# A change to a kernel

A Trainium2 kernel in Tile for eight cores. Each change is traced through the code before it is run; then its result is given, and at the end why.

## The inputs

From the reference program:

~~~python
kernel_name = 'mk_seq_preln_d1_jaxref_r8_59a183'
~~~

The reference program's inputs, by name, type and shape, before any split over the cores:

~~~text
L0_attn_x: bfloat16 [8, 512, 128]
L0_attn_qkv_w: bfloat16 [128, 16, 192]
L0_attn_qkv_b: bfloat16 [16, 192]
L0_attn_out_w: bfloat16 [16, 64, 128]
L0_attn_out_b: bfloat16 [128]
L0_ffn_Wqkv: bfloat16 [6, 128, 3072]
L0_ffn_q_scale: bfloat16 [6, 64]
L0_ffn_k_scale: bfloat16 [6, 64]
L0_ffn_Wo: bfloat16 [6, 1024, 128]
L0_ffn_ln_g: bfloat16 [6, 128]
L0_ffn_ln_b: bfloat16 [6, 128]
L0_ffn_W1: bfloat16 [6, 128, 682]
L0_ffn_b1: bfloat16 [6, 682]
L0_ffn_W2: bfloat16 [6, 341, 128]
L0_ffn_b2: bfloat16 [6, 128]
~~~

## The kernel

This version passes the check below. Lines that stand in the diff are not repeated here, as marked.

~~~python
import numpy as np
import ml_dtypes
from concourse import mybir
import concourse.bass as bass
A = mybir.AluOpType
F = mybir.ActivationFunctionType
BF = mybir.dt.bfloat16
F32 = mybir.dt.float32
NEG = -1.0e30
DEPTH = 6
EXPSET = "natural_log_exp_and_others"
def input_shard_spec():
    return {"L0_attn_x": (("core_a", "core_b", "hbm"), None, None)}
def _consts():
    half = np.arange(0, 64, 2, dtype=np.float64)
    inv_freq = 1.0 / 10000.0 ** (half / 64)
    base = (half + 0.4 * 64) / (1.4 * 64)
    def rot(pos, expo):
        m = np.zeros((64, 64))
        c, s = np.cos(pos * inv_freq), np.sin(pos * inv_freq)
        sc = base**expo
        i = np.arange(32)
        m[i, i] = c * sc
        m[i + 32, i] = -s * sc
        m[i + 32, i + 32] = c * sc
        m[i, i + 32] = s * sc
        return m
    rq = np.stack([rot(p, p / 16.0) for p in range(64)], 1)
    rk = np.stack([rot(p, -p / 16.0) for p in range(64)], 1)
    one = np.concatenate([rk, rq], 1)
    rope = np.zeros((128, 128, 128))
    rope[0:64, :, 0:64] = one
    rope[64:128, :, 64:128] = one
    rope = rope.reshape(128, -1)
    r64 = np.kron(np.eye(2), rot(-64, 4.0))
    ident = np.eye(128)
    p = np.arange(128)
    pk = p % 32
    c = np.arange(32)
    own = np.where(c[None] >= pk[:, None], 0.0, NEG)
    nxt = np.where(c[None] <= pk[:, None], 0.0, NEG)
# ... lines 42 to 61 stand in the diff
    for k, v in parts.items():
        offs[k] = (o, v.shape[1])
        o += v.shape[1]
        cols.append(v)
    b16 = ml_dtypes.bfloat16
    return np.concatenate(cols, 1).astype(b16), offs, rope.astype(b16), np.eye(128, dtype=np.float32)
def kernel(tc, ins, outs):
    nc = tc.nc
    mm = nc.tensor.matmul
    act = nc.scalar.activation
    V = nc.vector
    cst_np, offs, rope_np, idf_np = _consts()
    cst_d = nc.inline_tensor(cst_np, name="cst_tab")
    rope_d = nc.inline_tensor(rope_np, name="rope_tab")
    idf_d = nc.inline_tensor(idf_np, name="idf_tab")
    import contextlib
    with contextlib.ExitStack() as es:
        wp = es.enter_context(tc.sbuf_pool(name="wp", bufs=1))
        sm = es.enter_context(tc.sbuf_pool(name="sm", bufs=2))
        ps = es.enter_context(tc.psum_pool(name="ps", bufs=4))
        def pst(shape, H, dt=F32):
# ... lines 83 to 90 stand in the diff
        def C(k):
# ... lines 92 to 119 stand in the diff
            o += n
        for nm in ("L0_ffn_q_scale", "L0_ffn_k_scale"):
            for _ in range(2):
                nc.sync.dma_start(out=rows[:, o : o + 64], in_=ins[nm][:, :])
                o += 64
        idf = wp.tile([128, 128], F32, name="idf")
        nc.sync.dma_start(out=idf[:], in_=idf_d[:, :])
        ropes = wp.tile([128, 128, 128], BF, name="ropes")
        nc.sync.dma_start(out=ropes[:].rearrange("p a b -> p (a b)"), in_=rope_d[:, :])
        tset = nc.scalar.preload_act_table_set(EXPSET)
        epsc = wp.tile([128, 1], F32, name="epsc")
        V.memset(epsc[:], 1e-5)
# ... lines 132 to 137 stand in the diff
        cols = wp.tile([128, 11, 6], F32, name="cols")
        V.memset(cols[:], 0.0)
        for i, (o, n) in enumerate(segs):
            nc.tensor.transpose(pcols[0:n, i, 0:6], rows[0:6, o : o + n], ident[0:6, 0:6])
        for i, (o, n) in enumerate(segs):
            if n == 85:
                V.tensor_copy(cols[0:n, i, :], pcols[0:n, i, 0:6])
        for lo, hi in ((0, 2), (3, 5), (6, 11)):
            V.tensor_copy(cols[:, lo:hi, :], pcols[:, lo:hi, 0:6])
        pcol0 = pst([128, 3, 8], 1, BF)
        for c in range(3):
            nc.tensor.transpose(pcol0[:, c, :], b0r[:, c].rearrange("b t d -> b (t d)"), ident[0:8, 0:8])
        b0 = wp.tile([128, 3, 8], F32, name="b0")
        V.tensor_copy(b0[:], pcol0[:])
        b0v = wp.tile([128, 8], BF, name="b0v")
        V.tensor_copy(b0v[:], pcol0[:, 2, :])
        pob = bank(1)
        for b in range(8):
# ... lines 156 to 172 stand in the diff
            tc.add_manual_dep(later.ins, earlier.ins.name,
                              mybir.DependencyInfo(mybir.DependencyClass.NoSync, mybir.DependencyReason.SCHED_ONLY),
                              reason="row tiles of one PSUM bank")
        last_gelu = [None]
        def exp_tables():
            w = nc.scalar.preload_act_table_set(EXPSET)
            if last_gelu[0] is not None:
                nosync(w, last_gelu[0])
            return w
        def norm_av(pav, nh, h0, otile, rslot):
            V.reciprocal(rslot[:, h0 : h0 + nh], pav[:, 0:nh, 64])
            V.tensor_tensor(
                out=otile[:, h0 : h0 + nh, :], in0=pav[:, 0:nh, 0:64],
                in1=rslot[:, h0 : h0 + nh].unsqueeze(2).to_broadcast([128, nh, 64]), op=A.mult)
        HG = ((0, 6), (6, 5), (11, 5))
        def to_ot(otile, ot, off, H):
            pt = pst([128, 8, 128], H, BF)
            of = otile[:].rearrange("p h d -> p (h d)")
# ... lines 191 to 300 stand in the diff
            wo_l = sb.tile([128, 8, 128], BF, name="wo")
            nc.sync.dma_start(out=wo_l[:], in_=ins["L0_ffn_Wo"][l].rearrange("(b p) e -> p b e", p=128))
            w1_l = sb.tile([128, 682], BF, name="w1")
            nc.sync.dma_start(out=w1_l[:], in_=ins["L0_ffn_W1"][l])
# ... lines 305 to 312 stand in the diff
            b1p = sb.tile([128, 6], F32, name="b1p")
            for i in range(6):
                o, n = segs[i]
                mm(pb1[0:n, i : i + 1], lhsT=w1_l[:, o : o + n], rhs=lnb[:], start=True, stop=True, skip_group_check=True)
# ... lines 317 to 330 stand in the diff
                for i in range(4):
                    pp = pst([128, 2, 256], H)
                    for j in range(2):
                        o = 1024 * w + 256 * i + 128 * j
                        mm(pp[:, j], lhsT=wqkv[l][:, o : o + 128], rhs=xsv, start=True, stop=True)
                    act(sq[:, 2 * i : 2 * i + 2, :], pp[:], F.Square)
                    dst, sc = qk[w][:, 2 * i : 2 * i + 2, :], cols[:, 9 + w, l : l + 1]
                    if i == 3:
                        act(dst, pp[:], F.Copy, scale=sc)
                    else:
                        V.tensor_scalar(out=dst, in0=pp[:], scalar1=sc, scalar2=None, op0=A.mult)
                    yield 0.66
            for w in (1, 0):
                sq = sqs[w]
                pss = bank(H)
                for i in range(8):
                    for g in range(4):
                        mm(pss[32 * g : 32 * g + 32, 0:64], lhsT=C("sel")[:, 32 * i : 32 * i + 32],
                           rhs=sq[:, i, 64 * g : 64 * g + 64], start=(i == 0), stop=(i == 7),
                           tile_position=(0, 32 * g), skip_group_check=True)
                rn = sb.tile([128, 64], F32, name=f"rn{w}_{H}", bufs=1)
                V.tensor_scalar(out=rn[:], in0=pss[:, 0:64], scalar1=1e-24, scalar2=None, op0=A.max)
# ... lines 353 to 358 stand in the diff
                    pp = bank(H)
                    mm(pp[:], lhsT=xs[:, 1 + 128 * tb : 129 + 128 * tb],
                       rhs=wqkv[l][:, 2048 + 512 * hv : 2048 + 512 * hv + 512], start=True, stop=True)
                    act(va[tb][:, 8 * hv : 8 * hv + 8, 0:64], pp[:].rearrange("p (h d) -> p h d", d=64), F.Copy)
                    yield 0.48
                nc.sync.dma_start(out=vs[tb][32:128], in_=va[tb][0:96])
                if tb:
                    nc.sync.dma_start(out=vs[tb][0:32], in_=va[tb - 1][96:128])
            qa = sb.tile([128, 8, 256], BF, name=f"qa_{H}", bufs=1)
            kh = kx[:, :, 4 * H : 4 * H + 4, :]
# ... lines 369 to 380 stand in the diff
                dv = kh[:, :, :, 32:96] if w == 1 else qa[:].rearrange("p b (m s) -> p b m s", s=64)
                pp = pst([128, 32, 16], H)
                for pi in range(16):
                    P = 16 * j + pi
                    mm(pp[:, :, pi], lhsT=ropes[:, 64 * (1 - w) + P, :], rhs=src[:, :, P], start=True, stop=True,
                       skip_group_check=True)
                V.tensor_tensor(out=dv[:, :, :, 16 * j : 16 * j + 16], in0=pp[:].rearrange("p (b m) s -> p b m s", m=4),
                                in1=rv[:, :, 16 * j : 16 * j + 16].rearrange("p (b m) s -> p b m s", m=4), op=A.mult)
            for g in range(4):
                bcast(1, g)
                yield 0.48
            for j in range(4):
                rope(1, j)
                bcast(0, j)
                yield 0.6
            rope(0, 0)
            yield 0.6
            nch = 4 - H
            for i in range(2):
                pp = pst([128, 4, 4, 32], H)
                mm(pp[:, :, 0:nch, :], lhsT=C("r64"), rhs=kh[:, 4 * i : 4 * i + 4, 0:nch, 64:96], start=True, stop=True)
                act(kx[:, 4 * i : 4 * i + 4, 4 * H + 1 : 4 * H + 1 + nch, 0:32], pp[:, :, 0:nch, :], F.Copy)
                yield 0.48
                rope(0, 1 + i)
                yield 0.6
            rope(0, 3)
            yield 0.6
            pt_ = []
            for kb in range(2):
                pr = sb.tile([128, 2, 8, 64], BF, name=f"pr{kb}_{H}", bufs=1)
# ... lines 411 to 418 stand in the diff
                        c0, r1 = 32 * (g % 2), 64 * (g // 2)
                        for hh in range(2):
                            r = 64 * hh
# ... lines 422 to 427 stand in the diff
            HS[l, H] = pt_
        def back(l, H):
# ... lines 430 to 439 stand in the diff
                P, tb = pt_[kb], 2 * H + kb
                pavs = []
                for h0, nh in HG:
                    pav = pst([128, 6, 65], H)
                    pavs.append(pav)
                    for hi in range(nh):
                        h = h0 + hi
                        for g in range(4):
                            c0, r = 32 * (g % 2), 64 * (g // 2)
                            vv = va if g % 2 else vs
                            mm(pav[32 * g : 32 * g + 32, hi, :], lhsT=P[r : r + 64, h % 2, h // 2, c0 : c0 + 32],
                               rhs=vv[tb][r : r + 64, h, 0:65], start=(hi == 0), stop=True,
                               tile_position=(r, 32 * g), skip_group_check=True)
                yield 0.8
                for (h0, nh), pav in zip(HG, pavs):
                    norm_av(pav, nh, h0, ob, rall[:, l, 2 * H + kb])
                    yield 0.8
                to_ot(ob, ot, 128 * kb, H)
                yield 1.5
            py = bank(H)
            for b in range(8):
                mm(py[:, 0:256], lhsT=wo_l[:, b, :], rhs=ot[:, b, :], start=(b == 0), stop=(b == 7))
            ys = xsb[l % 2]
            V.tensor_tensor(out=ys[64:128, 2 + t0 : 258 + t0], in0=py[64:128, 0:256], in1=xr[64:128, t0 : t0 + 256], op=A.add)
            V.tensor_tensor(out=ys[0:64, 1 + t0 : 257 + t0], in0=py[0:64, 0:256], in1=xr[0:64, t0 : t0 + 256], op=A.add)
            V.tensor_tensor(out=x2[:, t0 : t0 + 256], in0=py[:, 0:256], in1=xr[:, t0 : t0 + 256], op=A.add)
            yield 1.8
            ysv = ys[:, 1 + t0 : 1 + t0 + 256]
            pm = bank(H)
            mm(pm[:, 0:256], lhsT=C("cent"), rhs=ysv, start=True, stop=True)
            xq = sb.tile([128, 256], BF, name=f"xq_{H}", bufs=1)
            act(xq[:], pm[:, 0:256], F.Square)
            pv = bank(H)
            mm(pv[:, 0:256], lhsT=C("ones"), rhs=xq[:], start=True, stop=True)
            rs = sb.tile([128, 256], F32, name=f"rs_{H}", bufs=1)
            act(rs[:], pv[:, 0:256], F.Ln, bias=epsc[:])
            rsb = sb.tile([128, 256], F32, name=f"rsb_{H}", bufs=1)
            act(rsb[:], rs[:], F.Exp, scale=-0.5)
            yield 1.8
            xg = sb.tile([128, 256], BF, name=f"xg_{H}", bufs=1)
            V.tensor_tensor(out=xg[:], in0=pm[:, 0:256], in1=rsb[:], op=A.mult)
            yield 0.6
            hs = []
            for c in range(3):
                pg = bank(H)
                for j, i in ((0, 3 + c), (1, c)):
                    o, n = segs[i]
                    mm(pg[0:n, 256 * j : 256 * j + 256], lhsT=w1g[:, o : o + n], rhs=xg[:], start=True, stop=True,
                       skip_group_check=True)
                gl = sb.tile([128, 256], BF, name=f"gl_{H}", bufs=3)
                hc = sb.tile([128, 256], BF, name=f"hc{c}_{H}", bufs=1)
                last_gelu[0] = act(gl[0:n, :], pg[0:n, 0:256], F.Gelu, bias=b1p[0:n, 3 + c : 4 + c])
                V.scalar_tensor_tensor(out=hc[0:n, :], in0=pg[0:n, 256:512], scalar=b1p[0:n, c : c + 1], in1=gl[0:n, :],
                                       op0=A.add, op1=A.mult)
                hs.append((hc, n))
            tsets[l, H] = exp_tables()
            po = bank(H)
            for c, (hc, n) in enumerate(hs):
                mm(po[:, 0:256], lhsT=w2_l[0:n, c, :], rhs=hc[0:n, :], start=(c == 0), stop=(c == 2))
            if l + 1 < DEPTH:
                xn_ = xsa[(l + 1) % 2]
                for lo in (64, 0):
                    o = 1 + lo // 64 + t0
                    V.scalar_tensor_tensor(out=xn_[lo : lo + 64, o : o + 256], in0=po[lo : lo + 64, 0:256],
                                           scalar=cols[lo : lo + 64, 8, l : l + 1],
# ... lines 505 to 512 stand in the diff
                try:
# ... lines 514 to 531 stand in the diff
        V.tensor_tensor(out=mine[:], in0=pf[:], in1=x1[:].rearrange("p a b -> p (a b)"), op=A.add)
        with tc.collective(replica_groups=[list(range(8))], shared_outs=[every[:]], sems=1) as cc:
            (recv,) = cc.sems
            cc.remote_dma_broadcast_einops(every[:], mine[:], remote_sem=recv, repeat="R p f -> S p R f")
            cc.wait_inc(recv, 16, acquire=[every[:]])
        for r in range(8):
            nc.sync.dma_start(out=outs[0][r].rearrange("(b p) e -> p b e", p=128),
                              in_=every[:, r, :].rearrange("p (b e) -> p b e", e=128))
~~~

## The check

Each version is built for the chip and then run in the instruction-level simulator with its race detector on. The run must end, and the outputs must be finite and agree with the reference within bounds. A version can fail by a data race, a semaphore race, a deadlock, NaN or inf, wrong values, a read of memory that it has not written, or a refusal by the build. The simulator fills memory that was never written with NaN and refuses most reads of bytes that still belong to an earlier tile. Tile gives a tile its slot at its first write; tiles of one tag take their slots in the order in which the code first writes them, while other ready work may be reordered; a deadlock over slots is found when the kernel is built.

## Change 1, to the kernel above

~~~diff
--- before.py
+++ after.py
@@ -42,20 +42,19 @@
     m64 = np.tile(np.where((p % 64 < 32)[:, None], nxt, own), (1, 2))
     m64z = m64.copy()
     m64z[0:32, 0:32] = NEG
-    mask8 = np.tile(m64, (1, 8))
-    maskz = np.tile(m64z, (1, 8))
     mask0 = np.where(p[None] >= p[:, None], 0.0, NEG)
     sel = np.zeros((128, 8, 32))
-    selt = np.zeros((128, 4, 8, 128))
+    selt = np.zeros((128, 8, 128))
+    gm = (p[:, None] // 32 == np.arange(4)[None]) * 1.0
     for i in range(8):
         for hh in range(2):
             h = 2 * i + hh
             sel[64 * hh : 64 * hh + 64, i, h] = 1.0
             for g in range(4):
-                selt[32 * g + h, g, i, 64 * hh : 64 * hh + 64] = 1.0
+                selt[32 * g + h, i, 64 * hh : 64 * hh + 64] = 1.0
     ones = np.full((128, 128), 1.0 / 128)
     parts = dict(
-        ident=ident, mask0=mask0, ones=ones, cent=np.eye(128) - ones, r64=r64, mask8=mask8, maskz=maskz,
+        ident=ident, mask0=mask0, ones=ones, cent=np.eye(128) - ones, r64=r64, m64=m64, m64z=m64z, gm=gm,
         sel=sel.reshape(128, -1), selt=selt.reshape(128, -1),
     )
     offs, cols, o = {}, [], 0
@@ -83,8 +82,7 @@
             return ps.tile(shape, dt, name=f"p{H}", tag=f"p{H}")
         def bank(H):
             return pst([128, 512], H)
-        l0_cm = tc.sbuf_pool(name="l0", bufs=1)
-        l0 = l0_cm.__enter__()
+        sb = es.enter_context(tc.sbuf_pool(name="sb", bufs=2))
         x_tok = wp.tile([128, 4, 128], BF, name="x_tok")
         nc.sync.dma_start(out=x_tok[:], in_=ins["L0_attn_x"].rearrange("o (b p) e -> p (o b) e", p=128))
         cst = wp.tile([128, cst_np.shape[1]], BF, name="cst")
@@ -92,28 +90,32 @@
             o, n = offs[k]
             return cst[:, o : o + n]
         ident = C("ident")
-        w0 = l0.tile([128, 3, 1024], BF, name="w0")
-        def load_w0(c):
-            nc.sync.dma_start(out=w0[:, c].rearrange("p (h d) -> p h d", d=64),
+        def load_w0(w0, c):
+            nc.sync.dma_start(out=w0[:, 1024 * c : 1024 * c + 1024].rearrange("p (h d) -> p h d", d=64),
                               in_=ins["L0_attn_qkv_w"][:, :, 64 * c : 64 * c + 64])
-        b0r = l0.tile([8, 3, 2, 64], BF, name="b0r")
-        load_w0(0)
+        def load_wo0(wo0):
+            nc.sync.dma_start(
+                out=wo0[:], in_=ins["L0_attn_out_w"].rearrange("(b t) d e -> (t d) b e", t=2)
+            )
+        w0 = sb.tile([128, 3072], BF, name="wqkv")
+        b0r_ = sb.tile([128, 8, 256], BF, name="sq0_0", bufs=1)
+        b0r = b0r_[0:8, 0:2].rearrange("p b t -> p (b t)")[:, 0:384].rearrange("p (c b d) -> p c b d", b=2, d=64)
+        load_w0(w0, 0)
         for c in range(3):
             nc.sync.dma_start(
                 out=b0r[:, c],
                 in_=ins["L0_attn_qkv_b"].rearrange("(b t) (c d) -> b c t d", t=2, c=3)[:, c],
             )
         nc.sync.dma_start(out=cst[:, 0:512], in_=cst_d[:, 0:512])
-        load_w0(1)
-        load_w0(2)
+        load_w0(w0, 1)
+        load_w0(w0, 2)
         nc.sync.dma_start(out=cst[:, 512:], in_=cst_d[:, 512:])
-        wo0 = l0.tile([128, 8, 128], BF, name="wo0")
-        nc.sync.dma_start(
-            out=wo0[:], in_=ins["L0_attn_out_w"].rearrange("(b t) d e -> (t d) b e", t=2)
-        )
-        ob_row = l0.tile([1, 128], BF, name="ob_row")
+        wo0 = sb.tile([128, 8, 128], BF, name="wo")
+        load_wo0(wo0)
+        ob_row = wp.tile([1, 128], BF, name="ob_row")
         nc.sync.dma_start(out=ob_row[:], in_=ins["L0_attn_out_b"].rearrange("(o e) -> o e", o=1))
-        rows = l0.tile([6, 682 + 3 * 128 + 4 * 64], BF, name="rows")
+        rows_ = sb.tile([128, 8, 256], BF, name="qk0_0", bufs=1)
+        rows = rows_[0:6].rearrange("p b t -> p (b t)")
         o = 0
         for nm, n in (("L0_ffn_b1", 682), ("L0_ffn_ln_g", 128), ("L0_ffn_ln_b", 128), ("L0_ffn_b2", 128)):
             nc.sync.dma_start(out=rows[:, o : o + n], in_=ins[nm][:, :])
@@ -132,6 +134,21 @@
         ones1 = wp.tile([1, 128], BF, name="ones1")
         V.memset(ones1[:], 1.0)
         rall = wp.tile([128, 7, 4, 16], F32, name="rall")
+        x1 = wp.tile([128, 4, 128], F32, name="x1")
+        xfin = wp.tile([128, 512], F32, name="xfin")
+        kx = wp.tile([128, 8, 8, 96], BF, name="kx")
+        nc.gpsimd.memset(kx[:, :, 0, 0:32], 0.0)
+        va = [wp.tile([128, 16, 66], BF, name=f"va{i}") for i in range(4)]
+        vs = [wp.tile([128, 16, 66], BF, name=f"vs{i}") for i in range(4)]
+        for t in va + vs:
+            nc.gpsimd.memset(t[:, :, 64:66], 1.0)
+        nc.gpsimd.memset(vs[0][0:32], 0.0)
+        def shift_bufs(nm):
+            t = wp.tile([128, 514], BF, name=nm)
+            nc.gpsimd.memset(t[64:128, 1:2], 0.0)
+            return t
+        xsa = [shift_bufs(f"xsa{i}") for i in range(2)]
+        xsb = [shift_bufs(f"xsb{i}") for i in range(2)]
         pcols = pst([128, 16, 8], 0, BF)
         segs = [(0, 128), (128, 128), (256, 85), (341, 128), (469, 128), (597, 85),
                 (682, 128), (810, 128), (938, 128), (1066, 128), (1194, 128)]
@@ -156,17 +173,17 @@
             mm(pob[0:1, 0:128], lhsT=b0v[:, b : b + 1], rhs=wo0[:, b, :], start=(b == 0), stop=(b == 7))
         obr = wp.tile([1, 128], BF, name="obr")
         V.tensor_tensor(out=obr[:], in0=pob[0:1, 0:128], in1=ob_row[:], op=A.add)
-        def ln_tok(src, dst, l):
+        def ln_tok(src, dst, nb):
             st = sm.tile([128, 4, 6], F32, name="ln_st")
             mv = sm.tile([128, 4, 2], F32, name="ln_mv")
-            for b in range(4):
+            for b in range(nb):
                 V.bn_stats(out=st[:, b, :], in_=src[:, b, :])
-            for b in range(4):
+            for b in range(nb):
                 V.bn_aggr(out=mv[:, b, :], in_=st[:, b, :])
             rs = sm.tile([128, 4], F32, name="ln_rs")
-            act(rs[:], mv[:, :, 1], F.Ln, bias=epsc[:])
-            act(rs[:], rs[:], F.Exp, scale=-0.5)
-            for b in range(4):
+            act(rs[:, 0:nb], mv[:, 0:nb, 1], F.Ln, bias=epsc[:])
+            act(rs[:, 0:nb], rs[:, 0:nb], F.Exp, scale=-0.5)
+            for b in range(nb):
                 V.tensor_scalar(out=dst[:, b, :], in0=src[:, b, :], scalar1=mv[:, b, 0:1], scalar2=rs[:, b : b + 1],
                                 op0=A.subtract, op1=A.mult)
         def nosync(later, earlier):
@@ -191,110 +208,117 @@
             for b in range(8):
                 nc.tensor.transpose(pt[:, b, :], of[:, 128 * b : 128 * b + 128], ident)
             V.tensor_copy(ot[:, :, off : off + 128], pt[:])
-        xn = sm.tile([128, 4, 128], BF, name="xn")
-        ln_tok(x_tok, xn, 0)
-        xnT = l0.tile([128, 512], BF, name="xnT")
-        ptx = pst([128, 4, 128], 0, BF)
-        for b in range(4):
-            nc.tensor.transpose(ptx[:, b, :], xn[:, b, :], ident)
-        V.tensor_copy(xnT[:], ptx[:].rearrange("p a b -> p (a b)"))
-        x1 = wp.tile([128, 4, 128], F32, name="x1")
-        qT = l0.tile([128, 8, 512], BF, name="qT")
-        kT = l0.tile([128, 8, 512], BF, name="kT")
-        v0 = l0.tile([128, 4, 16, 66], BF, name="v0")
-        V.memset(v0[:, :, :, 64:65], 1.0)
-        for b in range(8):
-            for c, dst in ((0, qT), (1, kT)):
+        def l0_qkv(b, w0, xnT, qk0, v0):
+            for c in range(2):
                 pp = bank(c)
-                mm(pp[:], lhsT=w0[:, c, 128 * b : 128 * b + 128], rhs=xnT[:], start=True, stop=True)
+                mm(pp[:], lhsT=w0[:, 1024 * c + 128 * b : 1024 * c + 128 * b + 128], rhs=xnT[:], start=True, stop=True)
+                dst = qk0[2 * c + b // 4][:, b % 4, :]
                 if c == 0:
-                    V.tensor_scalar(out=dst[:, b, :], in0=pp[:], scalar1=b0[:, c, b : b + 1], scalar2=None, op0=A.add)
+                    V.tensor_scalar(out=dst, in0=pp[:], scalar1=b0[:, c, b : b + 1], scalar2=None, op0=A.add)
                 else:
-                    act(dst[:, b, :], pp[:], F.Identity, bias=b0[:, c, b : b + 1])
-        for tb in range(4):
-            for hv in range(2):
-                pp = bank(hv)
-                mm(pp[:], lhsT=xnT[:, 128 * tb : 128 * tb + 128], rhs=w0[:, 2, 512 * hv : 512 * hv + 512],
-                   start=True, stop=True)
-                V.tensor_copy(v0[:, tb, 8 * hv : 8 * hv + 8, 0:64], pp[:].rearrange("p (h d) -> p h d", d=64))
-        o0 = [l0.tile([128, 16, 64], BF, name=f"o0_{b}") for b in range(4)]
-        PO = (0, 512, 896, 1152)
-        HG0 = ((0, 6), (6, 6), (12, 4))
-        for h0, nh in HG0:
-            p0 = l0.tile([128, 6, 1280], BF, name="p0", bufs=2)
-            for hp in range(nh // 2):
-                b = (h0 + 2 * hp) // 2
-                for kbs in ((0,), (1, 3), (2,)):
-                    pps = [bank(0), bank(1)]
-                    off = 0
-                    for n_, kb in enumerate(kbs):
-                        n = 512 - 128 * kb
+                    act(dst, pp[:], F.Identity, bias=b0[:, c, b : b + 1])
+            tb, hv = b // 2, b % 2
+            pp = bank(b % 2)
+            mm(pp[:], lhsT=xnT[:, 128 * tb : 128 * tb + 128], rhs=w0[:, 2048 + 512 * hv : 2560 + 512 * hv],
+               start=True, stop=True)
+            V.tensor_copy(v0[tb][:, 8 * hv : 8 * hv + 8, 0:64], pp[:].rearrange("p (h d) -> p h d", d=64))
+        def l0_half(H, st, safe):
+            w0, wo0, xnT, qk0, v0 = st
+            T = (lambda i: i % 2) if H == 0 else (lambda i: 1)
+            banks = [[(0, 0, 2), (1, 1, 1)]] if H == 0 else [[(0, 2, 2), (1, 2, 2)], [(2, 2, 2), (3, 3, 1)]]
+            seg, off = {}, 0
+            for bk in banks:
+                for kb, q0, nq in bk:
+                    seg[kb] = (off, q0)
+                    off += 128 * nq
+            ncol = off
+            o0 = [sb.tile([128, 16, 64], BF, name=f"ob_{1 - H}", bufs=2) for _ in range(2)]
+            for b in range(8):
+                if H == 0:
+                    l0_qkv(b, w0, xnT, qk0, v0)
+                qT, kT = qk0[b // 4][:, b % 4], qk0[2 + b // 4][:, b % 4]
+                p0 = sb.tile([128, 2, 896], BF, name="p0", bufs=3)
+                sc = []
+                for bk in banks:
+                    pps = [bank(T(0)), bank(T(1))]
+                    for n_, (kb, q0, nq) in enumerate(bk):
+                        o = seg[kb][0] - seg[bk[0][0]][0]
                         for hh in range(2):
                             r = 64 * hh
-                            mm(pps[hh][:, off : off + n], lhsT=kT[r : r + 64, b, 128 * kb : 128 * kb + 128],
-                               rhs=qT[r : r + 64, b, 128 * kb : 512], start=(n_ == 0), stop=False,
+                            mm(pps[hh][:, o : o + 128 * nq], lhsT=kT[r : r + 64, 128 * kb : 128 * kb + 128],
+                               rhs=qT[r : r + 64, 128 * q0 : 128 * q0 + 128 * nq], start=(n_ == 0), stop=False,
                                tile_position=(r, 0), skip_group_check=True)
-                        off += n
                     for hh in range(2):
-                        off = 0
-                        for kb in kbs:
-                            mm(pps[hh][:, off : off + 128], lhsT=ident, rhs=C("mask0"), start=False, stop=True,
-                               skip_group_check=True)
-                            off += 512 - 128 * kb
+                        for kb, q0, nq in bk:
+                            if kb == q0:
+                                o = seg[kb][0] - seg[bk[0][0]][0]
+                                mm(pps[hh][:, o : o + 128], lhsT=ident, rhs=C("mask0"), start=False, stop=True,
+                                   skip_group_check=True)
+                    sc.append((pps, seg[bk[0][0]][0], sum(128 * x[2] for x in bk)))
+                if safe:
                     for hh in range(2):
-                        off = 0
-                        for kb in kbs:
-                            n = 512 - 128 * kb
-                            act(p0[:, 2 * hp + hh, PO[kb] : PO[kb] + n], pps[hh][:, off : off + n], F.Exp, scale=0.125)
-                            off += n
-            for qb in range(4):
-                pav = pst([128, 6, 65], qb % 2)
-                for hi in range(nh):
-                    for kb in range(qb + 1):
-                        o = PO[kb] + 128 * (qb - kb)
-                        mm(pav[:, hi, :], lhsT=p0[:, hi, o : o + 128], rhs=v0[:, kb, h0 + hi, 0:65],
-                           start=(hi == 0 and kb == 0), stop=(kb == qb), skip_group_check=True)
-                norm_av(pav, nh, h0, o0[qb], rall[:, 6, qb])
-        ot0 = l0.tile([128, 8, 512], BF, name="ot0")
-        for tb in range(4):
-            to_ot(o0[tb], ot0, 128 * tb, tb % 2)
-        py = bank(0)
-        for tb in range(4):
-            for b in range(8):
-                mm(py[:, 128 * tb : 128 * tb + 128], lhsT=ot0[:, b, 128 * tb : 128 * tb + 128], rhs=wo0[:, b, :],
-                   start=(b == 0), stop=False, skip_group_check=True)
-            mm(py[:, 128 * tb : 128 * tb + 128], lhsT=ones1[:], rhs=obr[:], start=False, stop=True,
-               skip_group_check=True)
-        V.tensor_tensor(out=x1[:].rearrange("p a b -> p (a b)"), in0=py[:], in1=x_tok[:].rearrange("p a b -> p (a b)"), op=A.add)
-        l0_cm.__exit__(None, None, None)
-        xn2 = sm.tile([128, 4, 128], BF, name="xn")
-        ln_tok(x1, xn2, 1)
-        ptx = pst([128, 4, 128], 0, BF)
-        for b in range(4):
-            nc.tensor.transpose(ptx[:, b, :], xn2[:, b, :], ident)
-        def shift_bufs(nm):
-            t = wp.tile([128, 514], BF, name=nm)
-            V.memset(t[64:128, 1:2], 0.0)
-            return t
-        kx = wp.tile([128, 8, 8, 96], BF, name="kx")
-        nc.gpsimd.memset(kx[:, :, 0, 0:32], 0.0)
-        va = [wp.tile([128, 16, 66], BF, name=f"va{i}") for i in range(4)]
-        vs = [wp.tile([128, 16, 66], BF, name=f"vs{i}") for i in range(4)]
-        for t in va:
-            nc.gpsimd.memset(t[:, :, 64:66], 1.0)
-        nc.gpsimd.memset(vs[0][0:32], 0.0)
-        xsa = [shift_bufs(f"xsa{i}") for i in range(2)]
-        xsb = [shift_bufs(f"xsb{i}") for i in range(2)]
-        xr = sm.tile([128, 512], F32, name="xr", tag="xr")
-        V.tensor_copy(xr[:], ptx[:].rearrange("p a b -> p (a b)"))
-        def shift(dst, src, t0, n):
-            act(dst[0:64, 1 + t0 : 1 + t0 + n], src[0:64, t0 : t0 + n], F.Copy)
-            nc.gpsimd.tensor_copy(dst[64:128, 2 + t0 : 2 + t0 + n], src[64:128, t0 : t0 + n])
-        for H in range(2):
-            shift(xsa[0], xr, 256 * H, 256)
-        sb = es.enter_context(tc.sbuf_pool(name="sb", bufs=2, reuse_waits="tile"))
-        LW, HS = {}, {}
-        XR = {-1: xr}
+                        ss = sm.tile([128, 896], BF, name="sf_s", bufs=1)
+                        for pps, o, n in sc:
+                            V.tensor_copy(ss[:, o : o + n], pps[hh][:, 0:n])
+                        for qb in range(2 * H, 2 * H + 2):
+                            pt = pst([128, 4, 128], 0, BF)
+                            for kb in range(qb + 1):
+                                o = seg[kb][0] + 128 * (qb - seg[kb][1])
+                                nc.tensor.transpose(pt[:, kb, :], ss[:, o : o + 128], ident)
+                            m = sm.tile([128, 8], F32, name="sf_m", bufs=1)
+                            V.reduce_max(m[:, 0:1], pt[:, 0 : qb + 1].rearrange("p a b -> p (a b)"), axis=mybir.AxisListType.X)
+                            nb = sm.tile([128, 512], BF, name="sf_n", bufs=1)
+                            V.tensor_scalar(out=nb[:, 0:128], in0=m[:, 0:1].to_broadcast([128, 128]), scalar1=-1.0,
+                                            scalar2=None, op0=A.mult)
+                            for kb in range(qb + 1):
+                                o = seg[kb][0] + 128 * (qb - seg[kb][1])
+                                pps, ob_, n = [x for x in sc if x[1] <= o < x[1] + x[2]][0]
+                                mm(pps[hh][:, o - ob_ : o - ob_ + 128], lhsT=nb[:, 0:128], rhs=ident, start=False, stop=True,
+                                   skip_group_check=True)
+                for pps, o, n in sc:
+                    for hh in range(2):
+                        act(p0[:, hh, o : o + n], pps[hh][:, 0:n], F.Exp, scale=0.125)
+                yield 1.0
+                pav = pst([128, 2, 2, 65], T(b))
+                for i in range(2):
+                    qb = 2 * H + i
+                    for hh in range(2):
+                        for kb in range(qb + 1):
+                            o = seg[kb][0] + 128 * (qb - seg[kb][1])
+                            mm(pav[:, i, hh, :], lhsT=p0[:, hh, o : o + 128], rhs=v0[kb][:, 2 * b + hh, 0:65],
+                               start=(i + hh + kb == 0), stop=(kb == qb), skip_group_check=True)
+                for i in range(2):
+                    rs = rall[:, 6, 2 * H + i, 2 * b : 2 * b + 2]
+                    V.reciprocal(rs, pav[:, i, :, 64])
+                    V.tensor_tensor(out=o0[i][:, 2 * b : 2 * b + 2, :], in0=pav[:, i, :, 0:64],
+                                    in1=rs.unsqueeze(2).to_broadcast([128, 2, 64]), op=A.mult)
+                yield 1.0
+            ot0 = sb.tile([128, 8, 256], BF, name="qa_1", bufs=1)
+            for i in range(2):
+                to_ot(o0[i], ot0, 128 * i, T(i))
+            yield 1.0
+            py = bank(1)
+            for i in range(2):
+                for b in range(8):
+                    mm(py[:, 128 * i : 128 * i + 128], lhsT=ot0[:, b, 128 * i : 128 * i + 128], rhs=wo0[:, b, :],
+                       start=(b == 0), stop=False, skip_group_check=True)
+                mm(py[:, 128 * i : 128 * i + 128], lhsT=ones1[:], rhs=obr[:], start=False, stop=True,
+                   skip_group_check=True)
+            xh = x1[:, 2 * H : 2 * H + 2]
+            V.tensor_tensor(out=xh.rearrange("p a b -> p (a b)"), in0=py[:, 0:256],
+                            in1=x_tok[:, 2 * H : 2 * H + 2].rearrange("p a b -> p (a b)"), op=A.add)
+            xn2 = sm.tile([128, 2, 128], BF, name="xn2", bufs=1)
+            ln_tok(xh, xn2, 2)
+            yield 1.0
+            ptx = pst([128, 2, 128], 1, BF)
+            for i in range(2):
+                nc.tensor.transpose(ptx[:, i, :], xn2[:, i, :], ident)
+            pf = ptx[:].rearrange("p a b -> p (a b)")
+            t0 = 256 * H
+            V.tensor_copy(xsa[0][64:128, 2 + t0 : 258 + t0], pf[64:128])
+            act(xsa[0][0:64, 1 + t0 : 257 + t0], pf[0:64], F.Copy)
+            V.tensor_copy(XR[-1][:, t0 : t0 + 256], pf)
+        LW, HS, XR, X2, tsets = {}, {}, {}, {}, {}
         def setup(l):
             wq = sb.tile([128, 3072], BF, name="wqkv")
             nc.sync.dma_start(out=wq[:], in_=ins["L0_ffn_Wqkv"][l])
@@ -305,8 +329,6 @@
             w2_l = sb.tile([128, 3, 128], BF, name="w2")
             nc.sync.dma_start(out=w2_l[:, 0:2, :], in_=ins["L0_ffn_W2"][l][0:256].rearrange("(b p) e -> p b e", p=128))
             nc.sync.dma_start(out=w2_l[0:85, 2, :], in_=ins["L0_ffn_W2"][l][256:341])
-            w1g = sb.tile([128, 682], BF, name="w1g")
-            V.tensor_scalar(out=w1g[:], in0=w1_l[:], scalar1=cols[:, 6, l : l + 1], scalar2=None, op0=A.mult)
             lnb = sb.tile([128, 1], BF, name="lnb")
             V.tensor_copy(lnb[:], cols[:, 7, l : l + 1])
             pb1 = bank(1)
@@ -317,14 +339,15 @@
             for i in range(6):
                 n = segs[i][1]
                 V.tensor_tensor(out=b1p[0:n, i : i + 1], in0=pb1[0:n, i : i + 1], in1=cols[0:n, i, l : l + 1], op=A.add)
-            LW[l] = (wq, wo_l, w1_l, w2_l, w1g, b1p)
-        def front(l, H):
+            V.tensor_scalar(out=w1_l[:], in0=w1_l[:], scalar1=cols[:, 6, l : l + 1], scalar2=None, op0=A.mult)
+            LW[l] = (wq, wo_l, w1_l, w2_l, w1_l, b1p)
+        def front(l, H, safe):
             wqkv = {l: LW[l][0]}
-            tset = tsets.get((l - 1, H), tset0)
+            tset = tsets.get((l - 1, H), tset0[0])
             xs = xsa[l % 2]
             t0 = 256 * H
             xsv = xs[:, 1 + t0 : 1 + t0 + 256]
-            qk, rnb, sqs, rnh = [None, None], [None, None], [None, None], [None, None]
+            qk, rnb, sqs, rnh, rnx = ([None, None] for _ in range(5))
             for w in (1, 0):
                 qk[w] = sb.tile([128, 8, 256], BF, name=f"qk{w}_{H}", bufs=1)
                 sq = sqs[w] = sb.tile([128, 8, 256], BF, name=f"sq{w}_{H}", bufs=1)
@@ -353,6 +376,9 @@
                 nosync(act(rn[:], rn[:], F.Ln), tset)
                 rnh[w] = sb.tile([128, 64], BF, name=f"rnh{w}_{H}", bufs=1)
                 act(rnh[w][:], rn[:], F.Exp, scale=-0.5)
+                rnx[w] = sb.tile([128, 4, 64], BF, name=f"rnx{w}_{H}", bufs=1)
+                V.tensor_tensor(out=rnx[w][:], in0=rnh[w][:].unsqueeze(1).to_broadcast([128, 4, 64]),
+                                in1=C("gm").unsqueeze(2).to_broadcast([128, 4, 64]), op=A.mult)
                 yield 0.9
             for tb in range(2 * H, 2 * H + 2):
                 for hv in range(2):
@@ -369,12 +395,12 @@
             for w in (1, 0):
                 rnb[w] = sb.tile([128, 8, 256], BF, name=f"rnb{w}", tag=f"sq{w}_{H}", bufs=1)
             def bcast(w, g):
-                pp = pst([128, 8, 64], H)
-                for b in range(8):
-                    o = 128 * (8 * g + b)
-                    mm(pp[:, b], lhsT=C("selt")[:, o : o + 128], rhs=rnh[w][:], start=True, stop=True,
-                       skip_group_check=True)
-                act(rnb[w][:, :, 64 * g : 64 * g + 64], pp[:], F.Copy)
+                pp = pst([128, 2, 256], H)
+                for j in range(2):
+                    b = 2 * g + j
+                    mm(pp[:, j], lhsT=C("selt")[:, 128 * b : 128 * b + 128], rhs=rnx[w][:].rearrange("p g s -> p (g s)"),
+                       start=True, stop=True, skip_group_check=True)
+                act(rnb[w][:, 2 * g : 2 * g + 2, :], pp[:], F.Copy)
             def rope(w, j):
                 src = qk[w][:].rearrange("p b (m s) -> p (b m) s", s=64)
                 rv = rnb[w][:].rearrange("p b (m s) -> p (b m) s", s=64)
@@ -411,8 +437,8 @@
                 pt_.append(pr)
                 pps = [pst([128, 8, 64], H), pst([128, 8, 64], H)]
                 for hh in range(2):
-                    mm(pps[hh][:].rearrange("p a b -> p (a b)"), lhsT=ident, rhs=C("maskz" if H + kb == 0 else "mask8"),
-                       start=True, stop=False, skip_group_check=True)
+                    mk = C("m64z" if H + kb == 0 else "m64").unsqueeze(1).to_broadcast([128, 8, 64])
+                    mm(pps[hh][:], lhsT=ident, rhs=mk, start=True, stop=False, skip_group_check=True)
                 for b in range(8):
                     for g in range(4):
                         w = 4 * kb + g
@@ -422,6 +448,22 @@
                             mm(pps[hh][r1 : r1 + 64, b, c0 : c0 + 32], lhsT=kh[r : r + 64, b, w // 2, c0 : c0 + 64],
                                rhs=qa[r : r + 64, b, 32 * w : 32 * w + 32], start=False, stop=True,
                                tile_position=(r, r1), skip_group_check=True)
+                if safe:
+                    for hh in range(2):
+                        pf = pps[hh][:].rearrange("p a b -> p (a b)")
+                        ss = sm.tile([128, 896], BF, name="sf_s", bufs=1)
+                        V.tensor_copy(ss[:, 0:512], pf)
+                        pt = pst([128, 4, 128], H, BF)
+                        for c in range(4):
+                            nc.tensor.transpose(pt[:, c, :], ss[:, 128 * c : 128 * c + 128], ident)
+                        m = sm.tile([128, 8], F32, name="sf_m", bufs=1)
+                        V.reduce_max(m[:], pt[:].rearrange("p c (h s) -> p (c h) s", s=64), axis=mybir.AxisListType.X)
+                        nb = sm.tile([128, 512], BF, name="sf_n", bufs=1)
+                        V.tensor_scalar(out=nb[:].rearrange("p (c s) -> p c s", s=64),
+                                        in0=m[:].unsqueeze(2).to_broadcast([128, 8, 64]), scalar1=-1.0, scalar2=None, op0=A.mult)
+                        for c in range(4):
+                            mm(pf[:, 128 * c : 128 * c + 128], lhsT=nb[:, 128 * c : 128 * c + 128], rhs=ident,
+                               start=False, stop=True, skip_group_check=True)
                 for hh in range(2):
                     act(pr[:, hh], pps[hh][:], F.Exp, scale=8.0)
                 yield 1.2
@@ -430,10 +472,11 @@
             _, wo_l, w1_l, w2_l, w1g, b1p = LW[l]
             t0 = 256 * H
             pt_ = HS[l, H]
+            if H == 0 and l + 1 < DEPTH:
+                XR[l] = sm.tile([128, 512], F32, name="xr", tag="xr")
             if H == 0:
-                XR[l] = sm.tile([128, 512], F32, name="xr", tag="xr")
                 X2[l] = sm.tile([128, 512], F32, name="x2", tag="x2")
-            xr, xr_n, x2 = XR[l - 1], XR[l], X2[l]
+            xr, xr_n, x2 = XR[l - 1], (XR[l] if l + 1 < DEPTH else xfin), X2[l]
             ot = sb.tile([128, 8, 256], BF, name=f"ot_{H}", tag=f"sq0_{H}", bufs=1)
             for kb in range(2):
                 ob = sb.tile([128, 16, 64], BF, name=f"ob_{H}", bufs=2)
@@ -505,8 +548,7 @@
                                            in1=x2[lo : lo + 64, t0 : t0 + 256], op0=A.add, op1=A.add)
             V.scalar_tensor_tensor(out=xr_n[:, t0 : t0 + 256], in0=po[:, 0:256], scalar=cols[:, 8, l : l + 1],
                                    in1=x2[:, t0 : t0 + 256], op0=A.add, op1=A.add)
-        tset0, tsets, X2 = tset, {}, {}
-        def merge(gens):
+        def merge(*gens):
             live = [[0.0, i, g] for i, g in enumerate(gens)]
             while live:
                 e = min(live)
@@ -514,18 +556,45 @@
                     e[0] += next(e[2])
                 except StopIteration:
                     live.remove(e)
-        setup(0)
-        merge([front(0, 0)])
-        for l in range(DEPTH):
-            merge([back(l, 0), front(l, 1)])
-            if l + 1 < DEPTH:
-                setup(l + 1)
-                merge([back(l, 1), front(l + 1, 0)])
+        tset0 = [tset]
+        def network(safe):
+            if safe:
+                w0_ = sb.tile([128, 3072], BF, name="wqkv")
+                for c in range(3):
+                    load_w0(w0_, c)
+                wo0_ = sb.tile([128, 8, 128], BF, name="wo")
+                load_wo0(wo0_)
+                tset0[0] = nc.scalar.preload_act_table_set(EXPSET)
+                tsets.clear()
+                last_gelu[0] = None
             else:
-                merge([back(l, 1)])
-        xr = XR[DEPTH - 1]
-        mine = wp.tile([128, 512], BF, name="mine")
-        every = sb.tile([128, 8, 512], BF, name="every", tag="every", bufs=1)
+                w0_, wo0_ = w0, wo0
+            xn = sm.tile([128, 4, 128], BF, name="xn", bufs=1)
+            ln_tok(x_tok, xn, 4)
+            xnT = sb.tile([128, 512], BF, name="xnT", bufs=1)
+            ptx = pst([128, 4, 128], 0, BF)
+            for b in range(4):
+                nc.tensor.transpose(ptx[:, b, :], xn[:, b, :], ident)
+            V.tensor_copy(xnT[:], ptx[:].rearrange("p a b -> p (a b)"))
+            qk0 = [sb.tile([128, 8, 256], BF, name=f"{n}_1", bufs=1)[:].rearrange("p (b c) t -> p b (c t)", c=2)
+                   for n in ("qk0", "qk1", "sq0", "sq1")]
+            st = (w0_, wo0_, xnT, qk0, [va[2], va[3], vs[2], vs[3]])
+            XR[-1] = sm.tile([128, 512], F32, name="xr", tag="xr")
+            merge(l0_half(0, st, safe))
+            setup(0)
+            merge(l0_half(1, st, safe), front(0, 0, safe))
+            for l in range(DEPTH):
+                merge(back(l, 0), front(l, 1, safe))
+                if l + 1 < DEPTH:
+                    setup(l + 1)
+                    merge(back(l, 1), front(l + 1, 0, safe))
+                else:
+                    merge(back(l, 1))
+        network(False)
+        xr = xfin
+        mine = sb.tile([128, 512], BF, name="xnT", bufs=1)
+        every_ = [sb.tile([128, 8, 256], BF, name=f"{n}_0", bufs=1) for n in ("qk0", "qk1")]
+        every = wp.tile([128, 8, 512], BF, name="every")
         pf = bank(0)
         for tb in range(4):
             nc.tensor.transpose(pf[:, 128 * tb : 128 * tb + 128], xr[:, 128 * tb : 128 * tb + 128], idf[:])
~~~

### Trace

1. The hunks in order:
- `_consts`: masks become `m64`, `m64z` (64 columns each), `gm` is new, `selt` shrinks to 1024 columns.
- Loading: pool `l0` goes. `w0` takes tag `wqkv`, `wo0` tag `wo`, `b0r` tag `sq0_0`, `rows` tag `qk0_0`.
- `wp`: `x1`, `xfin`, `kx`, `va`, `vs`, `xsa`, `xsb` are made early, with memsets on the Pool engine.
- `ln_tok` takes a block count.
- Layer 0 becomes `l0_qkv` and `l0_half`, with V in `va[2], va[3], vs[2], vs[3]` and Q/K in four `_1` tags.
- `setup` scales `w1_l` in place.
- `front` gains `rnx`, a new `bcast`, broadcast masks and a `safe` branch.
- `back` writes `xfin` in the last layer.
- `merge(*gens)`, `network(False)`, and new places for `mine` and `every`.

2. Constants. The first DMA covers `cst[:, 0:512]`: ident, mask0, ones and cent, four times 128, exactly 512. The total is 640 + 64 + 64 + 4 + 256 + 1024 = 2052 columns, or 4104 bytes. `rnx` row 32g+h holds `rnh` only in column group g, and `selt[32*g+h, i, ...]` is 1 for every g, so the contraction over 128 rows picks one nonzero term. Values agree with the old `bcast`. Each output half is 256 fp32, and two fill 2 KiB, one bank.

3. Space. `wp`: ropes 32768, `va`/`vs` 16896, `kx` 12288, `every` 8192, `cst` 4104, shift buffers 4112, `x1` and `xfin` 4096, `rall` 1792, and about 2.2 KB of others: about 86 KB. `sb`: `wqkv` 12288, `wo` 4096, w1 and w2 4264, qk and sq 32768, `qa` 8192, `pr` 8192, `ob` 8192, `p0` 10752, and about 17 KB of small tiles: about 106 KB. `sm` adds about 10 KB. The sum is near 202 KB against about 208 KiB usable by the Trainium skill's SBUF page. The margin is above 5 KiB; it fits. The `sf_*` tiles are never made, since only `network(False)` is called.

4. Do the shared tags deadlock? `wqkv` has two slots: `w0`, then `setup(0)`. `setup(1)` needs `w0` released, and its last reader is `l0_qkv(7)`, much earlier in the code. `wo0` is last read at the end of `l0_half(1)`, before `setup(1)`. `rows` and `b0r` are consumed by the transposes before `front(0, 0)` writes `qk0_0` and `sq0_0`. Q/K in the `_1` tags are last read in `l0_half(1)`, before `front(0, 1)`. No cycle shows.

5. PSUM. With H = 1, `T` is always 1, and the two bank groups each hold two tiles: four `p1` tiles live at once against bufs=4. The exps free them before `pav`. Group one is 256 + 256 = 512 columns, group two 256 + 128 = 384; 896 fills `p0`. `start=(n_ == 0)` clears the bank and the second segment overwrites on clear bits, which is the PSUM page's one-`first_mm` idiom. `front(0, 0)` uses tag `p0`, four other banks.

6. Who writes V before the first read? The old code filled `v0` for all four `tb` before any attention. Now V is computed inside the b loop:
`tb, hv = b // 2, b % 2`
`V.tensor_copy(v0[tb][:, 8 * hv : 8 * hv + 8, 0:64], ...)`.
Trips: b=0 writes `v0[0]` heads 0–7; b=1 `v0[0]` heads 8–15; b=2 `v0[1]` heads 0–7; b=3 `v0[1]` heads 8–15; b=7 `v0[3]` heads 8–15.

7. The read in the same trip of `l0_half(0)` is
`rhs=v0[kb][:, 2 * b + hh, 0:65]` for `qb = 2 * H + i` and `for kb in range(qb + 1)`.
At b=0, H=0, i=1: qb=1, so kb runs 0, 1. kb=1, hh=0 reads `v0[1][:, 0, 0:65]`, that is `va[3][:, 0, 0:65]`. The writer of head 0 in `v0[1]` is trip b=2. b=1 likewise reads heads 2 and 3 of `v0[1]` too early. From b=2 the order is right: b=2 reads heads 4 and 5, written in that trip; b=4 reads heads 8 and 9, written at b=3.

8. Could another writer cover these bytes? `va` tiles are fresh in `wp`, and the only earlier write is `nc.gpsimd.memset(t[:, :, 64:66], 1.0)`, columns 64 and 65. The zero memset touches only `vs[0][0:32]`. `front` writes `va[tb]` for tb 2 and 3 only at H=1, much later. Columns 0:64 of `va[3]` heads 0–3 therefore have no writer in code order.

9. Could reordering rescue it? `merge(l0_half(0, st, safe))` has one generator, so the b=0 `pav` matmuls are traced before the b=2 `tensor_copy`. The tracked relation is then write-after-read, so the copy waits for the read. The read is premature on every schedule. The K/Q side is sound: b reads `qk0[b // 4][:, b % 4]`, written in full by `l0_qkv(b)` in that trip.

10. Remaining places. `w1_l` is scaled after the `pb1` matmuls that need it unscaled, and Tile orders that pair. `xfin` gets both halves from `back(5, 0)` and `back(5, 1)` before the final transposes. The mask's zero-step moving operand, 8 × 64, fits one bank. `every_` is allocated and unused. `reuse_waits="tile"` is dropped; its effect is not shown. The `safe` branches are dead code.

11. Forecast: the first fault met is certain: the b=0 attention-times-V matmul of `l0_half(0)` reads `va[3]` heads 0 and 1, columns 0:64, before any write. The bytes hold the simulator's NaN, so NaN is the alternative label. The root event is a read of unwritten memory, ahead of any downstream symptom.

Verdict before the run: it reads memory that it has not written, or goes out of bounds (chance of passing: 3 in 100).

### Result

The version read memory that it had not written, or went out of bounds.

~~~text
concourse.bass_interp.WorkerFailure: Worker process crashed during simulation: 1 (exit code 1), 2 (exit code 1), 3 (exit code 1), 4 (exit code 1), 5 (exit code 1), 6 (exit code 1), 7 (exit code 1), 8 (exit code 1)
Worker 1 raised RuntimeError: Attempt to read data for sbuf tensor va3_149 (id: 24) accessed memory that's partially uninitialized
(The other workers' errors are in this exception's `raised`, and on stderr.)
~~~

## Trying a fix

Steps 7 and 8 found this fault. Tensor `va3_149` is `va[3]`, the tile behind `v0[1]`; it is "partially uninitialized" because its ones columns were set and heads 0 and 1 were not. All projections must precede the head loop; trip 0 alone needs two V tiles.

~~~diff
--- before.py
+++ after.py
@@ -234,7 +234,8 @@
             ncol = off
             o0 = [sb.tile([128, 16, 64], BF, name=f"ob_{1 - H}", bufs=2) for _ in range(2)]
+            if H == 0:
+                for b in range(8):
+                    l0_qkv(b, w0, xnT, qk0, v0)
             for b in range(8):
-                if H == 0:
-                    l0_qkv(b, w0, xnT, qk0, v0)
                 qT, kT = qk0[b // 4][:, b % 4], qk0[2 + b // 4][:, b % 4]
                 p0 = sb.tile([128, 2, 896], BF, name="p0", bufs=3)
~~~

Eight `l0_qkv` calls now write heads 0 to 15 of all four V tiles before the first `pav` matmul is traced, so each read waits for its writer. Each `bank` tile is still drained within its call, so no slots are held longer and no space is added. A second fault hidden behind the first remains the main risk, in the new layer-0 order or the reused tags, since the simulator stopped early. Chance of passing: 80 in 100.

The patched version passed the check.

The pass confirms that filling all V slices ahead of the head loop cures the fault and that nothing hidden behind it fails this check; the patched version was not run on a chip. "All projections must precede the head loop" is too strong: trip b needs only Q/K block b and heads 2b, 2b+1 of `v0[0]` and `v0[1]`. With one V fill per trip no order of the fills would do, since trip 0 needs heads from both `v0[0]` and `v0[1]`. Two fills in trip 0, and those of heads 8 to 15 of both tiles by trip 4, would keep the projections inside the head loop.

## Why change 1 failed

Tile orders a read only after writes that come before it in the code; a write that comes later waits for the read instead. A version can fail the check by a read of unwritten bytes, as this matmul's read does. Before the change, the loop over `tb` and `hv` filled all of `v0` ahead of any attention. A chip would be harmed: heads 0 to 3 of query block 1 would be computed from bytes that are not V.

The trace in hindsight. Steps 6 to 9 decided it, and they hold. Step 10's "`every_` is allocated and unused" is inexact: those tiles are never written, and Tile gives a slot only at the first write. Step 3's "about 2.2 KB of others" is low: the remaining `wp` tiles in the printed lines (`x_tok`, `idf`, `cols`, `ones1`, `ob_row`, `obr`, `b0`, `b0v` and `epsc`) come to 2684 bytes per partition, which leaves its conclusion standing. The pass of the patched version settles the doubts about space, slot deadlock and the dropped `reuse_waits="tile"` for this check.

To carry over. When a producer that ran to completion before its consumer is moved into the consumer's loop, list for each trip which slices are written and which are read, along every index; here the V block index ran behind the key-block index of the first two trips.
